# MoE tail rescheduled: early up-projections parked raw in SBUF, GELU as its own step, the BF16 staging buffer overlaid on the hidden buffer, six expert-weight slots, sum banks moved to psV

A Trainium2 kernel in raw Bass, reviewed for correctness before it was run.

## The reference

~~~python
import numpy as np
import jax
import jax.numpy as jnp
def _softmax(x, axis=-1):
    return jax.nn.softmax(x, axis=axis)
def _gelu(x):
    return jax.nn.gelu(x, approximate=True)
def _silu(x):
    return jax.nn.silu(x)
def _sigmoid(x):
    return jax.nn.sigmoid(x)
def _layernorm(x, axis=-1, eps=1e-05):
    m = jnp.mean(x, axis=axis, keepdims=True)
    v = jnp.var(x, axis=axis, keepdims=True)
    return (x - m) / jnp.sqrt(v + eps)
def _scatter_add(tgt, idx, src, axis=0):
    return tgt.at[idx].add(src)
def _segment_sum(src, seg, n):
    return jax.ops.segment_sum(src, seg, n)
kernel_name = 'mk_decoder_preln_d1_seqx_r8_bef544'
def setup_inputs(seed: int=0):
    np.random.seed(seed)
    _w = jnp.asarray
    def _rec_inputs():
        import jax
        import jax.numpy as jnp
        _rk = jax.random.key(seed)
        x = -0.0005207 + 1.001 * jax.random.normal(jax.random.fold_in(_rk, 1), (4, 256, 128), jnp.float32)
        _lenS = 256 - jax.random.randint(jax.random.fold_in(_rk, 7), (4,), 0, max(1, 256 // 4) + 1, jnp.int32)
        _lenS2 = 256 - jax.random.randint(jax.random.fold_in(_rk, 8), (4,), 0, max(1, 256 // 4) + 1, jnp.int32)
        _ctx_1024P = jax.random.normal(jax.random.fold_in(_rk, 11), (4, 16, 128), jnp.float32)
        _ctx_1024c = jax.random.dirichlet(jax.random.fold_in(_rk, 511), 0.3 * jnp.ones((16,), jnp.float32), (4, 256))
        _ctx_1024t = jnp.einsum('bsk,bkd->bsd', _ctx_1024c, _ctx_1024P)
        _ctx_1024t = _ctx_1024t * jax.lax.rsqrt(jnp.mean(jnp.square(_ctx_1024t)) + 1e-12) * 0.953939
        ctx_1024 = -1.39393e-06 + 0.999914 * (_ctx_1024t + 0.3 * jax.random.normal(jax.random.fold_in(_rk, 611), (4, 256, 128), jnp.float32))
        return (x, ctx_1024)
    x, ctx_1024 = _rec_inputs()
    def _L0_attn_setup():
        import math
        import jax, jax.numpy as jnp
        import numpy as np
        B, S, H = (2, 256, 128)
        NH = 16
        HD = H // NH
        THETA = 10000.0
        def _rope_cache(seq_len, head_dim, theta):
            inv_freq = 1.0 / theta ** (jnp.arange(0, head_dim, 2, dtype=jnp.float32) / head_dim)
            pos = jnp.arange(seq_len, dtype=jnp.float32)
            freqs = jnp.outer(pos, inv_freq)
            emb = jnp.concatenate([freqs, freqs], -1)
            return (jnp.cos(emb), jnp.sin(emb))
        def _apply_rotary(x, cos, sin):
            d = x.shape[-1] // 2
            x1, x2 = (x[..., :d], x[..., d:])
            rotated = jnp.concatenate([-x2, x1], -1)
            return x * cos + rotated * sin
        key = jax.random.key(seed)
        ks = jax.random.split(key, 5)
        scale = 1.0 / math.sqrt(H)
        return {'x': jax.random.normal(ks[0], (B, S, H), jnp.float32), 'Wq': jax.random.normal(ks[1], (H, H), jnp.float32) * scale, 'Wk': jax.random.normal(ks[2], (H, H), jnp.float32) * scale, 'Wv': jax.random.normal(ks[3], (H, H), jnp.float32) * scale, 'Wo': jax.random.normal(ks[4], (H, H), jnp.float32) * scale}
    _L0_attn_all = _L0_attn_setup()
    _L0_attn_in = {k: v for k, v in _L0_attn_all.items() if k in ('Wq', 'Wk', 'Wv', 'Wo')}
    del _L0_attn_all
    def _L0_xattn_setup():
        import jax, jax.numpy as jnp
        import numpy as np
        DIM = 128
        HEADS = 16
        HEAD_DIM = DIM // HEADS
        SCALE = HEAD_DIM ** (-0.5)
        key = jax.random.key(seed)
        ks = jax.random.split(key, 6)
        B, Nq, Nkv = (2, 128, 256)
        s = DIM ** (-0.5)
        return {'x': jax.random.normal(ks[0], (B, Nq, DIM), jnp.float32), 'mem': jax.random.normal(ks[1], (B, Nkv, DIM), jnp.float32), 'W_kv': jax.random.normal(ks[2], (DIM, 2 * DIM), jnp.float32) * s, 'W_q': jax.random.normal(ks[3], (DIM, DIM), jnp.float32) * s, 'W_proj': jax.random.normal(ks[4], (DIM, DIM), jnp.float32) * s, 'b_proj': jax.random.normal(ks[5], (DIM,), jnp.float32) * 0.01}
    _L0_xattn_all = _L0_xattn_setup()
    _L0_xattn_in = {k: v for k, v in _L0_xattn_all.items() if k in ('W_kv', 'W_q', 'W_proj', 'b_proj')}
    del _L0_xattn_all
    def _L0_ffn_setup():
        import jax, jax.numpy as jnp
        import numpy as np
        B, T, H = (8, 256, 128)
        F = 512
        E = 8
        TOP_K = 2
        key = jax.random.key(seed)
        ks = jax.random.split(key, 6)
        s_h = 1.0 / np.sqrt(H)
        s_f = 1.0 / np.sqrt(F)
        return {'hidden_states': jax.random.normal(ks[0], (B, T, H), dtype=jnp.float32), 'gate_w': jax.random.uniform(ks[1], (H, E), minval=-s_h, maxval=s_h, dtype=jnp.float32), 'w1': jax.random.uniform(ks[2], (E, H, F), minval=-s_h, maxval=s_h, dtype=jnp.float32), 'b1': jax.random.uniform(ks[3], (E, F), minval=-s_h, maxval=s_h, dtype=jnp.float32), 'w2': jax.random.uniform(ks[4], (E, F, H), minval=-s_f, maxval=s_f, dtype=jnp.float32), 'b2': jax.random.uniform(ks[5], (E, H), minval=-s_f, maxval=s_f, dtype=jnp.float32)}
    _L0_ffn_all = _L0_ffn_setup()
    _L0_ffn_in = {k: v for k, v in _L0_ffn_all.items() if k in ('gate_w', 'w1', 'b1', 'w2', 'b2')}
    del _L0_ffn_all
    return {'x': x, 'ctx_1024': ctx_1024, 'L0_attn_Wq': _L0_attn_in['Wq'], 'L0_attn_Wk': _L0_attn_in['Wk'], 'L0_attn_Wv': _L0_attn_in['Wv'], 'L0_attn_Wo': _L0_attn_in['Wo'], 'L0_xattn_W_kv': _L0_xattn_in['W_kv'], 'L0_xattn_W_q': _L0_xattn_in['W_q'], 'L0_xattn_W_proj': _L0_xattn_in['W_proj'], 'L0_xattn_b_proj': _L0_xattn_in['b_proj'], 'L0_ffn_gate_w': _L0_ffn_in['gate_w'], 'L0_ffn_w1': _L0_ffn_in['w1'], 'L0_ffn_b1': _L0_ffn_in['b1'], 'L0_ffn_w2': _L0_ffn_in['w2'], 'L0_ffn_b2': _L0_ffn_in['b2']}
def reference(x, ctx_1024, L0_attn_Wq, L0_attn_Wk, L0_attn_Wv, L0_attn_Wo, L0_xattn_W_kv, L0_xattn_W_q, L0_xattn_W_proj, L0_xattn_b_proj, L0_ffn_gate_w, L0_ffn_w1, L0_ffn_b1, L0_ffn_w2, L0_ffn_b2):
    import jax
    import jax.numpy as jnp
    def _L0_attn_ref(x, Wq, Wk, Wv, Wo):
        import math
        import jax, jax.numpy as jnp
        import numpy as np
        B, S, H = (2, 256, 128)
        NH = 16
        HD = H // NH
        THETA = 10000.0
        def _rope_cache(seq_len, head_dim, theta):
            inv_freq = 1.0 / theta ** (jnp.arange(0, head_dim, 2, dtype=jnp.float32) / head_dim)
            pos = jnp.arange(seq_len, dtype=jnp.float32)
            freqs = jnp.outer(pos, inv_freq)
            emb = jnp.concatenate([freqs, freqs], -1)
            return (jnp.cos(emb), jnp.sin(emb))
        def _apply_rotary(x, cos, sin):
            d = x.shape[-1] // 2
            x1, x2 = (x[..., :d], x[..., d:])
            rotated = jnp.concatenate([-x2, x1], -1)
            return x * cos + rotated * sin
        b, s, h = x.shape
        q = (x @ Wq.T).reshape(b, s, NH, HD).transpose(0, 2, 1, 3)
        k = (x @ Wk.T).reshape(b, s, NH, HD).transpose(0, 2, 1, 3)
        v = (x @ Wv.T).reshape(b, s, NH, HD).transpose(0, 2, 1, 3)
        cos, sin = _rope_cache(s, HD, THETA)
        q = _apply_rotary(q, cos, sin)
        k = _apply_rotary(k, cos, sin)
        scale = 1.0 / math.sqrt(HD)
        attn = jnp.einsum('bhqd,bhkd->bhqk', q, k) * scale
        causal = jnp.triu(jnp.ones((s, s), dtype=bool), k=1)
        attn = jnp.where(causal, -jnp.inf, attn)
        attn = jax.nn.softmax(attn, axis=-1)
        out = jnp.einsum('bhqk,bhkd->bhqd', attn, v)
        out = out.transpose(0, 2, 1, 3).reshape(b, s, h)
        return out @ Wo.T
    def _L0_xattn_ref(x, mem, W_kv, W_q, W_proj, b_proj):
        import jax, jax.numpy as jnp
        import numpy as np
        DIM = 128
        HEADS = 16
        HEAD_DIM = DIM // HEADS
        SCALE = HEAD_DIM ** (-0.5)
        B, Nkv, C = mem.shape
        Nq = x.shape[1]
        kv = (mem @ W_kv).reshape(B, Nkv, 2, HEADS, HEAD_DIM)
        k = kv[:, :, 0].transpose(0, 2, 1, 3)
        v = kv[:, :, 1].transpose(0, 2, 1, 3)
        q = (x @ W_q).reshape(B, Nq, HEADS, HEAD_DIM).transpose(0, 2, 1, 3)
        attn = jnp.einsum('bhqd,bhkd->bhqk', q, k) * SCALE
        attn = jax.nn.softmax(attn, axis=-1)
        out = jnp.einsum('bhqk,bhkd->bhqd', attn, v)
        out = out.transpose(0, 2, 1, 3).reshape(B, Nq, C)
        return out @ W_proj + b_proj
    def _L0_ffn_ref(hidden_states, gate_w, w1, b1, w2, b2):
        import jax, jax.numpy as jnp
        import numpy as np
        B, T, H = (8, 256, 128)
        F = 512
        E = 8
        TOP_K = 2
        b, t, h = hidden_states.shape
        seq_rep = hidden_states.mean(axis=1)
        router_logits = seq_rep @ gate_w
        probs = jax.nn.softmax(router_logits.astype(jnp.float32), axis=-1)
        top_w, top_i = jax.lax.top_k(probs, TOP_K)
        top_w = top_w / top_w.sum(axis=-1, keepdims=True)
        top_w = top_w.astype(hidden_states.dtype)
        combine = jnp.zeros((b, E), dtype=hidden_states.dtype)
        combine = combine.at[jnp.arange(b)[:, None], top_i].set(top_w)
        out = jnp.zeros_like(hidden_states)
        for e in range(E):
            hmid = jax.nn.gelu(jnp.einsum('bth,hf->btf', hidden_states, w1[e]) + b1[e], approximate=False)
            y = jnp.einsum('btf,fh->bth', hmid, w2[e]) + b2[e]
            out = out + combine[:, e][:, None, None] * y
        return out
    x = x + _L0_attn_ref(_layernorm(x, axis=-1), L0_attn_Wq, L0_attn_Wk, L0_attn_Wv, L0_attn_Wo)
    x = x + _L0_xattn_ref(_layernorm(x, axis=-1), ctx_1024, L0_xattn_W_kv, L0_xattn_W_q, L0_xattn_W_proj, L0_xattn_b_proj)
    x = x + _L0_ffn_ref(_layernorm(x, axis=-1), L0_ffn_gate_w, L0_ffn_w1, L0_ffn_b1, L0_ffn_w2, L0_ffn_b2)
    return x
_drawn_inputs = setup_inputs
def setup_inputs(seed=0):
    import zlib
    import numpy as np
    out = dict(_drawn_inputs(seed))
    spreads = {}
    factors = {'L0_xattn_b_proj': 5.532, 'L0_ffn_b1': 4.914, 'L0_ffn_b2': 3.775}
    for name, (base, spread) in spreads.items():
        noise = np.random.default_rng([zlib.crc32(name.encode()), seed]).standard_normal(out[name].shape)
        drawn = base * np.exp(spread * noise) if base else spread * noise
        out[name] = jnp.asarray(drawn.astype(out[name].dtype))
    for name, factor in factors.items():
        out[name] = (out[name] * factor).astype(out[name].dtype)
    return out
~~~

## The kernel before

This version passed the check below.

Parts that the change does not touch are left out, as marked.

~~~python
from contextlib import ExitStack
import concourse.bass as bass
from concourse import mybir
ALU = mybir.AluOpType
ACT = mybir.ActivationFunctionType
AX_X = mybir.AxisListType.X
F32 = mybir.dt.float32
BF16 = mybir.dt.bfloat16
U32 = mybir.dt.uint32
NB, S, D = 4, 256, 128
P = 128
NT = S // P
NH, HD = 16, 8
NG, GH = 4, 4
NE, TOPK, FF = 8, 2, 512
NC = FF // P
NPART = 3
ROWS = 96
MAXROW = 96
VW = 32
SCALE = float(HD) ** -0.5
EPS = 1e-5
UP_ALONE = 8
MASKED = -2.0 ** 100
FFN_HALVES = (-11, -3, 3, 10)
FFN_PACE = (2, 2, 2, 1)
LAG = 12
NJOB = 2 * NB
GRP_UNITS = (3, 4)
def plan():
    extra = {}
    def put(half, *step):
        extra.setdefault(half, []).append(step)
    start = [("ln_stats", 0, 0), ("ln_apply", 0, 0), ("ln_turn", 0, 0), ("ln_stats", 0, 1),
             ("ln_stats", 0, 2), ("ln_stats", 0, 3), ("ln_apply", 0, 1), ("init_stack", 0, 0), ("qk_self", 0, 0), ("ln_turn", 0, 1), ("constants", 0, 0), ("stack_write", 0, 0), ("stack_read", 0, 0),
             ("ln_apply", 0, 2), ("ln_apply", 0, 3), ("qk_self", 0, 1),
             ("ln_turn", 0, 2), ("ln_turn", 0, 3), ("ctx_turn", 1, 0), ("ctx_turn", 1, 1), ("ctx_turn", 1, 2),
             ("ctx_turn", 1, 3), ("init_v", 0, 0),
             ("init_stack", 0, 1), ("stack_write", 0, 1), ("stack_read", 0, 1), ("v_self", 0, 0), ("init_v", 0, 1)]
    for b in (2, 3):
        n = 8 * b - 16
        put(n + 1, "qk_self", 0, b)
        put(n + 7, "init_stack", 0, b)
        put(n + 9, "stack_write", 0, b)
        put(n + 11, "stack_read", 0, b)
        put(n + 13, "init_v", 0, b)
    for b in range(1, NB):
        put(8 * b + 1, "v_self", 0, b)
    for j in range(NJOB):
        s, b = divmod(j, NB)
        n = 2 * NG * j
        put(n + 2 * NG, "max_rows", s, b)
        m = n + LAG + 10
        put(m, "o_turn", s, b)
        put(m + 1, "o_back", s, b)
        put(m + 2, "o_proj", s, b)
        put(m + 2, "ln_stats", s + 1, b)
        put(m + 3, "ln_apply", s + 1, b)
        put(m + 4, "ln_turn", s + 1, b)
        if s == 0:
            put(m - 2, "k_cross", 1, b)
            put(m + 3, "stack_write_k", 1, b)
            put(m + 3, "v_cross", 1, b)
            put(m + 4, "stack_read_k", 1, b)
            put(m + 5, "q_cross", 1, b)
            put(m + 5, "stack_write", 1, b)
            put(m + 7, "stack_read", 1, b)
        else:
            put(m + 5, "route_mean", 2, b)
            put(m + 6, "route", 2, b)
            put(m + 7, "route_pick", 2, b)
    last = 2 * NG * NJOB + LAG
    for b, n in enumerate(FFN_HALVES):
        put(last + n, "moe_up", 0, b, 0)
        for q in range(1, 2 * TOPK):
            put(last + n + q * FFN_PACE[b] // 2, "moe_up", q // 2, b, q % 2)
            put(last + n + q * FFN_PACE[b] // 2, "moe_down", (q - 1) // 2, b, (q - 1) % 2)
        put(last + n + TOPK * FFN_PACE[b], "moe_down", TOPK - 1, b, 1)
        put(last + n + TOPK * FFN_PACE[b] + 1, "moe_out", 0, b)
    order = list(start)
    for half in range(last + 24):
        units = []
        for kind, m in (("scores_max", half), ("scores_exp", half - LAG)):
            n, h = divmod(m, 2)
            if 0 <= n < NJOB * NG:
                s, b = divmod(n // NG, NB)
                units += [(u - 2 * h, (kind, s, b, n % NG, u)) for u in range(2 * h, min(2 * h + 2, GRP_UNITS[s]))]
        order += [step for _, step in sorted(units, key=lambda unit: unit[0])]
        n, h = divmod(half - LAG - 2, 2)
        if 0 <= n < NJOB * NG:
            order.append(("values", *divmod(n // NG, NB), n % NG, h))
        order += extra.get(half, [])
    uses = {"ln_turn": 1, "qk_self": 2, "v_self": 1, "ctx_turn": 1, "k_cross": 1, "v_cross": 1, "q_cross": 1,
            "max_rows": 1, "o_turn": 2, "o_back": 1, "o_proj": 1, "route": 1}
    count, total, steps = [0, 0], 0, []
    a_unit = b_unit = 0
    norms = {}
    for kind, s, b, *g in order:
        misc = []
        for _ in range(uses.get(kind, 0)):
# ... lines 101 to 103 left out
            total += 1
        st = dict(kind=kind, s=s, b=b, g=g[0] if g else 0, u=g[1] if len(g) > 1 else 0, misc=misc, unit=0, norm=norms.get(kind, 0))
        if kind == "scores_max":
            st["unit"] = a_unit
# ... lines 108 to 112 left out
        steps.append(st)
    return steps, a_unit, b_unit
def a_units_until(job):
    return sum(NG * GRP_UNITS[j // NB] for j in range(job + 1))
def b_units_until(group):
    return sum(GRP_UNITS[n // (NG * NB)] for n in range(group + 1))
def build(nc, x, ctx_in, w_self, w_cross, b_proj, rope, gate_w, w1_biases, w2, out):
    steps, a_total, b_total = plan()
    use = {(st["kind"], st["s"], st["b"]): st["misc"] for st in steps if st["misc"]}
    scratch = nc.dram_tensor("scratch", [2, NB, 2, NPART, P, S], BF16).ap()
    with ExitStack() as ctx:
        def sb(name, shape, dt=F32):
            return ctx.enter_context(nc.sbuf_tensor(name, shape, dt))
        def sem(name):
            return ctx.enter_context(nc.semaphore(name))
        def sems(name, n=NB):
            return [sem(f"{name}{i}") for i in range(n)]
        res = sb("res", [P, NB, NT, D])
        ctx_tok = sb("ctx_tok", [P, NB, NT, D])
        wS = sb("wS", [P, 6, D])
        wC = sb("wC", [P, 4, D])
        gate_sb = sb("gate_sb", [P, NE])
        rope_sb = sb("rope_sb", [P, 2, S])
        bproj = sb("bproj", [P, D])
        ident = sb("ident", [P, P])
        ident16 = sb("ident16", [P, P], BF16)
        mask16 = sb("mask16", [P, GH, P], BF16)
        mask16T = sb("mask16T", [P, GH, P], BF16)
        ones = sb("ones", [P, P])
        neg_half = sb("neg_half", [P, NT])
        euler = sb("euler", [P, NE])
        stats = sb("stats", [P, NB, NT, 6])
        mv = sb("mv", [P, NB, NT, 2])
        rstd = sb("rstd", [P, NB, NT])
        xn = sb("xn", [P, NB, NT, D])
        xnT = sb("xnT", [P, NB, S])
        ctxT = sb("ctxT", [P, NB, S])
        rot = sb("rot", [P, 2, 2, 2, S])
        kc = sb("kc", [P, 2, S])
        parts = sb("parts", [P, NB, 2, NPART, S], BF16)
        stackQ = sb("stackQ", [MAXROW + 2, NB, NH, S], BF16)
        stackK = sb("stackK", [MAXROW + 2, NB, NH, S], BF16)
        V = sb("V", [P, NB, NT, NH, VW])
        negmax = sb("negmax", [P, NB, NH, NT])
        maxT = sb("maxT", [NT * NH, NB, 2, P], BF16)
        E = sb("E", [P, 3, GH, NT, S])
        oT = sb("oT", [P, 2, NG, S])
        rden = sb("rden", [P, 2, NT, NH])
        oN = sb("oN", [P, 2, NT, D])
        oNT = sb("oNT", [P, 2, S])
        seqsum = sb("seqsum", [P, NB, 1])
        small = sb("small", [P, NB, 8, NE])
        top_i = sb("top_i", [P, NB, NE], U32)
        b2row = sb("b2row", [1, NB, TOPK, D])
        NW = 4
        w1s = sb("w1s", [P, NW, FF + NC])
        w2s = sb("w2s", [P, NW, NC, D])
        hid = sb("hid", [P, 2, NC, S])
        psA = ctx.enter_context(nc.psum_tensor("psA", [P, 2, 512], F32))
        psB = ctx.enter_context(nc.psum_tensor("psB", [P, 2, 512], F32))
        psV = ctx.enter_context(nc.psum_tensor("psV", [P, 2, 512], F32))
        psM = ctx.enter_context(nc.psum_tensor("psM", [P, 2, 512], F32))
        def up_bank(q):
            if q < UP_ALONE:
                return psA[:, 0]
            return (psA[:, 0], psA[:, 1], psB[:, 0], psB[:, 1])[(q - UP_ALONE) % 4]
        def sum_bank(b):
            return psA[:, 1] if 2 * TOPK * b < UP_ALONE else psV[:, b % 2]
        x_in, ctx_loaded = sems("x_in"), sem("ctx_loaded")
        wS_in, wC_in, rope_in = sem("wS_in"), sem("wC_in"), sem("rope_in")
        gate_in, bproj_in = sem("gate_in"), sem("bproj_in")
        ones_set, ident_set, consts, stack_init, v_init = sem("ones_set"), sem("ident_set"), sem("consts"), sems("stack_init"), sem("v_init")
        misc_full, misc_taken = sems("misc_full", 2), sems("misc_taken", 2)
        var_ready, rstd_ready, xn_ready = sem("var_ready"), sem("rstd_ready"), sem("xn_ready")
        parts_self, parts_k, parts_q = sems("parts_self"), sems("parts_k"), sems("parts_q")
        scr_q, scr_k, part_written = sems("scr_q"), sems("scr_k"), sems("part_written", NB * NPART)
        q_in, k_in, maxrow_in = sems("q_in"), sems("k_in"), sems("maxrow_in")
        a_full, a_taken = sem("a_full"), sem("a_taken")
        b_full, b_taken = sem("b_full"), sem("b_taken")
        v_full, v_taken = sem("v_full"), sem("v_taken")
        oN_ready = sem("oN_ready")
        probs_ready = sem("probs_ready")
        seqrep, bias_added = sem("seqrep"), sem("bias_added")
        chosen, weights_ready = sem("chosen"), sem("weights_ready")
        b2_in, b2_scaled = sems("b2_in"), sem("b2_scaled")
        w1_in, w2_in, w2_scaled = sems("w1_in", NW), sems("w2_in", NW), sem("w2_scaled")
        up_full, gelu_done, down_done = sem("up_full"), sem("gelu_done"), sem("down_done")
        y_taken = sem("y_taken")
        stored = sem("stored")
        dve_own, pool_own, act_own = sem("dve_own"), sem("pool_own"), sem("act_own")
        block = ctx.enter_context(nc.Block())
        @block.sync
        def _(sp):
            for b in range(NB):
                sp.dma_start(res[:, b], x[b].rearrange("(t p) d -> p t d", p=P)).then_inc(x_in[b], 16)
                if b == 0:
                    sp.dma_start(wS[:, :, :], w_self).then_inc(wS_in, 16)
                    sp.dma_start(rope_sb[:, :, :], rope).then_inc(rope_in, 16)
            sp.dma_start(ctx_tok[:, :, :, :],
                         ctx_in.rearrange("b (t p) d -> p (b t) d", p=P)).then_inc(ctx_loaded, 16)
            sp.dma_start(wC[:, :, :], w_cross).then_inc(wC_in, 16)
            sp.dma_start(gate_sb[:, :], gate_w).then_inc(gate_in, 16)
            sp.dma_start(bproj[:, :], b_proj.partition_broadcast(P)).then_inc(bproj_in, 16)
            def write_parts(s, b, which, done):
                sp.dma_start(scratch[s, b, which].rearrange("i p t -> p i t"), parts[:, b, which]).then_inc(done, 16)
            def write_both(b, i):
                sp.dma_start(scratch[0, b, :, i].rearrange("w p t -> p w t"), parts[:, b, :, i]).then_inc(part_written[b * NPART + i], 16)
            def read_q(s, b, i):
                r = i * NPART * HD
                src = scratch[s, b, 0, i]
                thrice = bass.AP(src.tensor, src.offset, [[0, NPART], [NH * S, HD], [1, NH * S]])
                sp.dma_start(stackQ[r:r + NPART * HD, b], thrice).then_inc(q_in[b], 16)
            def read_k(s, b):
                for i in range(NPART):
                    r = i * NPART * HD
                    sp.dma_start(stackK[r:r + NPART * HD, b],
                                 scratch[s, b, 1].rearrange("i (d h) t -> (i d) h t", h=NH)).then_inc(k_in[b], 16)
            for st in steps:
                kind, s, b = st["kind"], st["s"], st["b"]
                if kind == "stack_write" and s == 0:
                    for i in range(NPART):
                        sp.wait_ge(parts_self[b], i + 1)
                        write_both(b, i)
                if kind == "stack_read" and s == 0:
                    sp.wait_ge(stack_init[b], 2)
                    for i in range(NPART - 1):
                        sp.wait_ge(part_written[b * NPART + i], 16)
                        read_q(s, b, i)
                    sp.wait_ge(part_written[b * NPART + NPART - 1], 16)
                    read_k(s, b)
                    read_q(s, b, NPART - 1)
                if kind == "stack_write_k":
                    sp.wait_ge(parts_k[b], NPART)
                    write_parts(s, b, 1, scr_k[b])
                if kind == "stack_read_k":
                    sp.wait_ge(b_full, b_units_until(NG * (b + 1) - 1))
                    sp.wait_ge(scr_k[b], 16)
                    read_k(s, b)
                if kind == "stack_write" and s == 1:
                    sp.wait_ge(parts_q[b], 1)
                    write_parts(s, b, 0, scr_q[b])
                if kind == "stack_read" and s == 1:
                    sp.wait_ge(scr_q[b], 16)
                    for i in range(NPART):
                        read_q(s, b, i)
                if kind == "max_rows":
# ... lines 259 to 262 left out
                if kind == "route_pick":
                    sp.wait_ge(chosen, b + 1)
                    for k in range(TOPK):
                        n = b * TOPK + k
                        e = sp.value_load(top_i[0:1, b, k:k + 1], min_val=0, max_val=NE - 1)
                        if n >= NW:
                            sp.wait_ge(down_done, 2 * (n - NW + 1))
                        sp.dma_start(w1s[:, n % NW, :],
                                     w1_biases[bass.ds(e, 1), 0:P].rearrange("e p f -> p (e f)")).then_inc(w1_in[n % NW], 16)
                        sp.dma_start(w2s[:, n % NW, :, :],
                                     w2[bass.ds(e, 1), 0:FF].rearrange("e (c p) d -> p (e c) d", p=P)).then_inc(w2_in[n % NW], 16)
                        sp.dma_start(b2row[:, b, k, :],
                                     w2[bass.ds(e, 1), FF:FF + 1].rearrange("e o d -> (e o) d")).then_inc(b2_in[b], 16)
                if kind == "moe_out":
                    sp.wait_ge(y_taken, b + 1)
                    sp.dma_start(out[b].rearrange("(t p) d -> p t d", p=P), res[:, b]).then_inc(stored, 16)
            sp.wait_ge(stored, 16 * NB)
        @block.gpsimd
        def _(pool):
            own = [0]
            def then(ins):
                own[0] += 1
                ins.then_inc(pool_own, 1)
                pool.wait_ge(pool_own, own[0])
            def split(src, dst, ready):
                pool.tensor_copy(dst[:, :, 0], src).then_inc(ready, 1)
                pool.wait_ge(ready, 1)
                then(pool.tensor_tensor(src, src, dst[:, :, 0], ALU.subtract))
                pool.tensor_copy(dst[:, :, 1], src).then_inc(ready, 1)
                pool.wait_ge(ready, 2)
                pool.tensor_tensor(dst[:, :, 2], src, dst[:, :, 1], ALU.subtract).then_inc(ready, 1)
            def constants():
                pool.memset(euler[:, :], 2.718281828459045).then_inc(consts, 1)
# ... lines 296 to 319 left out
            for st in steps:
# ... lines 321 to 351 left out
                if kind == "moe_up" and s == 0 and g == 0:
                    pool.wait_ge(weights_ready, b + 1)
                    pool.wait_ge(b2_in[b], 16 * TOPK)
                    for k in range(TOPK):
                        pool.tensor_scalar(b2row[:, b, k], b2row[:, b, k], small[0:1, b, 6, k:k + 1], None,
                                           ALU.mult).then_inc(b2_scaled, 1)
        @block.vector
        def _(dve):
            own = [0]
            def then(ins):
                own[0] += 1
                ins.then_inc(dve_own, 1)
                dve.wait_ge(dve_own, own[0])
            def split(src, dst, ready):
                dve.tensor_copy(dst[:, :, 0], src).then_inc(ready, 1)
                dve.wait_ge(ready, 1)
                then(dve.tensor_tensor(src, src, dst[:, :, 0], ALU.subtract))
                dve.tensor_copy(dst[:, :, 1], src).then_inc(ready, 1)
                dve.wait_ge(ready, 2)
                dve.tensor_tensor(dst[:, :, 2], src, dst[:, :, 1], ALU.subtract).then_inc(ready, 1)
            for st in steps:
                kind, s, b, g, misc, unit = st["kind"], st["s"], st["b"], st["g"], st["misc"], st["unit"]
# ... lines 374 to 404 left out
                if kind == "q_cross":
                    bank, k = misc[0]
                    dve.wait_ge(misc_full[bank], k)
                    qq, dst = rot[:, b % 2, 0, 0], parts[:, b, 0]
                    then(dve.tensor_copy(dst[:, 0], psM[:, bank, 0:S]))
                    dve.tensor_tensor(qq, psM[:, bank, 0:S], dst[:, 0], ALU.subtract).then_inc(misc_taken[bank], 1)
# ... lines 411 to 413 left out
                if kind == "scores_max":
                    u, bank = st["u"], unit % 2
                    dve.wait_ge(a_full, unit + 1)
                    if s == 0 and u == 0:
                        h, nh, t = g * GH, GH, 0
                    elif s == 0:
                        h, nh, t = g * GH + 2 * (u - 1), 2, 1
                    else:
                        h, nh, t = g * GH + 2 * (u % 2), 2, u // 2
                    dve.tensor_reduce(negmax[:, b, h:h + nh, t], psA[:, bank].rearrange("p (h k) -> p h k", h=nh),
                                      AX_X, ALU.max, negate=True).then_inc(a_taken, 1)
                if kind == "max_rows":
# ... lines 426 to 432 left out
                if kind == "o_turn":
                    for t, (bank, k) in enumerate(misc):
                        dve.wait_ge(misc_full[bank], k)
                        o = psM[:, bank].rearrange("p (h c) -> p h c", c=VW)
# ... lines 437 to 457 left out
                    then(dve.tensor_reduce(v[:, 3, 0:1], psM[:, bank, 0:NE], AX_X, ALU.max))
                    dve.tensor_scalar(v[:, 0], psM[:, bank, 0:NE], v[:, 3, 0:1], None,
                                      ALU.subtract).then_inc(misc_taken[bank], 1)
                if kind == "route_pick":
                    v = small[:, b]
                    dve.wait_ge(probs_ready, b + 1)
                    then(dve.max(v[:, 4], v[:, 1]))
                    dve.max_index(top_i[:, b, :], v[:, 4], v[:, 1]).then_inc(chosen, 1)
                    then(dve.tensor_tensor(v[:, 5, 0:1], v[:, 4, 0:1], v[:, 4, 1:2], ALU.add))
                    then(dve.reciprocal(v[:, 5, 1:2], v[:, 5, 0:1]))
                    dve.tensor_scalar(v[:, 6, 0:TOPK], v[:, 4, 0:TOPK], v[:, 5, 1:2], None,
                                      ALU.mult).then_inc(weights_ready, 1)
                    dve.wait_ge(weights_ready, b + 1)
                if kind == "moe_up" and g == 0:
                    n = b * TOPK + s
                    dve.wait_ge(w2_in[n % NW], 16 * (n // NW + 1))
                    dve.tensor_scalar(w2s[:, n % NW], w2s[:, n % NW], small[:, b, 6, s:s + 1], None,
                                      ALU.mult).then_inc(w2_scaled, 1)
                if kind == "moe_out":
                    dve.wait_ge(down_done, 2 * TOPK * (b + 1))
                    dve.tensor_tensor(res[:, b], res[:, b], sum_bank(b)[:, 0:S].rearrange("p (t d) -> p t d", t=NT),
                                      ALU.add).then_inc(y_taken, 1)
        @block.scalar
        def _(act):
            for st in steps:
                kind, s, b, g, misc, unit = st["kind"], st["s"], st["b"], st["g"], st["misc"], st["unit"]
                job = s * NB + b
                if kind == "ln_turn":
                    bank, k = misc[0]
                    act.wait_ge(misc_full[bank], k)
                    if s < 2:
                        act.activation(xnT[:, b, :], psM[:, bank, 0:S], ACT.Copy).then_inc(misc_taken[bank], 1)
                    else:
                        act.activation(xnT[:, b, :], psM[:, bank, 0:S], ACT.Copy,
                                       accum_out=seqsum[:, b, 0:1]).then_inc(misc_taken[bank], 1)
                if kind == "ctx_turn":
                    bank, k = misc[0]
                    act.wait_ge(misc_full[bank], k)
                    act.activation(ctxT[:, b, :], psM[:, bank, 0:S], ACT.Copy).then_inc(misc_taken[bank], 1)
                if kind in ("v_self", "v_cross"):
                    bank, k = misc[0]
                    act.wait_ge(misc_full[bank], k)
                    if kind == "v_self":
                        act.wait_ge(v_init, b + 1)
                    else:
                        act.wait_ge(v_full, NG * (b + 1))
                    act.activation(V[:, b, :, :, 0:HD],
                                   psM[:, bank, 0:S].rearrange("p (t h d) -> p t h d", t=NT, h=NH),
                                   ACT.Copy).then_inc(misc_taken[bank], 1)
                if kind == "k_cross":
                    bank, k = misc[0]
                    act.wait_ge(misc_full[bank], k)
                    if b >= 2:
                        act.wait_ge(parts_k[b - 2], NPART)
                    act.activation(kc[:, b % 2], psM[:, bank, 0:S], ACT.Copy).then_inc(misc_taken[bank], 1)
                if kind == "scores_exp":
                    grp = job * NG + g
                    u, bank = st["u"], unit % 2
                    if grp >= 3 and u == 0:
                        act.wait_ge(v_full, grp - 2)
                    act.wait_ge(b_full, unit + 1)
                    if s == 0 and u < 2:
                        dst = E[:, grp % 3, 2 * u:2 * u + 2, 0, :]
                    elif s == 0:
                        dst = E[:, grp % 3, :, 1, P:S]
                    else:
                        dst = E[:, grp % 3, 2 * (u % 2):2 * (u % 2) + 2, u // 2, :]
                    act.activation(dst, psB[:, bank].rearrange("p (h q) -> p h q", h=dst.shape[1]), ACT.Exp,
                                   scale=SCALE).then_inc(b_taken, 1)
                if kind == "values" and st["u"] == 1:
                    grp = job * NG + g
                    act.wait_ge(v_full, grp + 1)
                    if g == 0 and job >= 2:
                        for bank, k in use[("o_turn", *divmod(job - 2, NB))]:
                            act.wait_ge(misc_full[bank], k)
                    act.activation(oT[:, job % 2, g, :], psV[:, grp % 2, 0:S], ACT.Copy).then_inc(v_taken, 1)
                if kind == "o_back":
                    bank, k = misc[0]
                    act.wait_ge(misc_full[bank], k)
                    act.activation(oNT[:, job % 2, :], psM[:, bank, 0:S], ACT.Copy).then_inc(misc_taken[bank], 1)
                if kind == "moe_up":
                    n = b * TOPK + s
                    q = 2 * n + g
                    if q >= 4:
                        act.wait_ge(down_done, q - 3)
                    act.wait_ge(w1_in[n % NW], 16 * (n // NW + 1))
                    act.wait_ge(up_full, q + 1)
                    for c in range(2):
                        act.activation(hid[:, n % 2, 2 * g + c, :], up_bank(q)[:, c * S:(c + 1) * S], ACT.Gelu,
                                       bias=w1s[:, n % NW, FF + 2 * g + c:FF + 2 * g + c + 1]).then_inc(gelu_done, 1)
        @block.tensor
        def _(pe):
            def misc_free(bank, k):
                if k > 1:
                    pe.wait_ge(misc_taken[bank], k - 1)
            def taken(kind, s, b):
                for bank, k in use[(kind, s, b)]:
                    pe.wait_ge(misc_taken[bank], k)
            def turn(src, bank):
                for t in range(NT):
                    last = pe.transpose(psM[:, bank, t * P:(t + 1) * P], src[:, t, :], ident[:, :])
                return last
            for st in steps:
                kind, s, b, g, misc, unit = st["kind"], st["s"], st["b"], st["g"], st["misc"], st["unit"]
                job = s * NB + b
                for bank, k in misc[:1]:
                    misc_free(bank, k)
                bank, k = misc[0] if misc else (0, 0)
                if kind == "ln_turn":
                    if s == 0 and b == 0:
                        pe.wait_ge(ident_set, 1)
                    pe.wait_ge(xn_ready, st["norm"] + 1)
                    turn(xn[:, b], bank).then_inc(misc_full[bank], 1)
                if kind == "qk_self":
                    if b == 0:
                        pe.wait_ge(wS_in, 16)
                    taken("ln_turn", 0, b)
                    for i, (bank, k) in enumerate(misc):
                        misc_free(bank, k)
                        for a in range(2):
# ... lines 578 to 604 left out
                if kind == "scores_max":
                    u, bank = st["u"], unit % 2
                    if unit == 0:
                        pe.wait_ge(consts, 4)
                    if g == 0 and u == 0:
                        pe.wait_ge(q_in[b], 16 * NPART * (s + 1))
                        pe.wait_ge(k_in[b], 16 * NPART * (s + 1))
                    if unit >= 2:
                        pe.wait_ge(a_taken, unit - 1)
# ... lines 614 to 631 left out
                if kind == "scores_exp":
                    u, bank = st["u"], unit % 2
                    if g == 0 and u == 0:
                        pe.wait_ge(maxrow_in[b], 32 * (s + 1))
                    if unit >= 2:
                        pe.wait_ge(b_taken, unit - 1)
                    if s == 0 and u < 2:
                        heads, t, q0 = range(g * GH + 2 * u, g * GH + 2 * u + 2), 0, 0
                    elif s == 0:
                        heads, t, q0 = range(g * GH, (g + 1) * GH), 1, P
                    else:
                        heads, t, q0 = range(g * GH + 2 * (u % 2), g * GH + 2 * (u % 2) + 2), u // 2, 0
                    n = S - q0
                    for i, h in enumerate(heads):
                        last = pe.matmul(psB[:, bank, i * n:(i + 1) * n], stackK[:, b, h, t * P:(t + 1) * P],
                                         stackQ[:, b, h, q0:S], start=(s == 1 or i == 0), stop=(s == 1),
                                         skip_group_check=True)
                    if s == 0:
                        blocks = psB[:, bank].rearrange("p (h q) -> p h q", h=len(heads))[:, :, 0:P]
                        last = pe.matmul(blocks, ident16[:, :], mask16T[:, 0:len(heads), :], start=False, stop=True,
                                         skip_group_check=True)
                    last.then_inc(b_full, 1)
                if kind == "values":
                    grp, t = job * NG + g, st["u"]
                    if t == 0:
                        if grp >= 2:
                            pe.wait_ge(v_taken, grp - 1)
                        if g == 0:
                            taken("v_self" if s == 0 else "v_cross", s, b)
                        pe.wait_ge(b_taken, b_units_until(grp))
                    q0 = P if s == 0 and t == 1 else 0
                    for i in range(GH):
                        last = pe.matmul(psV[i * VW:(i + 1) * VW, grp % 2, q0:S], V[:, b, t, g * GH + i, :],
                                         E[:, grp % 3, i, t, q0:S], start=(t == 0), stop=(t == 1),
                                         skip_group_check=True, tile_position=(0, i * VW))
                    if t == 1:
                        last.then_inc(v_full, 1)
                if kind == "o_turn":
                    pe.wait_ge(v_taken, NG * (job + 1))
                    for t, (bank, k) in enumerate(misc):
                        misc_free(bank, k)
                        for i in range(NG):
                            last = pe.transpose(psM[:, bank, i * P:(i + 1) * P], oT[:, job % 2, i, t * P:(t + 1) * P],
                                                ident[:, :])
# ... lines 676 to 679 left out
                if kind == "o_proj":
                    taken("o_back", s, b)
                    w = wS[:, 5, :] if s == 0 else wC[:, 3, :]
                    for t in range(NT):
                        last = pe.matmul(psM[:, bank, t * P:(t + 1) * P], oNT[:, job % 2, t * P:(t + 1) * P], w,
                                         start=True, stop=True)
                    last.then_inc(misc_full[bank], 1)
                if kind == "route":
                    if b == 0:
                        pe.wait_ge(gate_in, 16)
                    pe.wait_ge(seqrep, b + 1)
                    pe.matmul(psM[:, bank, 0:NE], xn[:, b, 0, :], gate_sb[:, :], start=True,
                              stop=True).then_inc(misc_full[bank], 1)
                if kind == "moe_up":
                    n = b * TOPK + s
                    q = 2 * n + g
                    if q == 0:
                        taken("ln_turn", 2, b)
                        pe.wait_ge(a_taken, a_total)
                    elif q <= UP_ALONE:
                        pe.wait_ge(gelu_done, 2 * q)
                    elif q == UP_ALONE + 1:
                        pe.wait_ge(y_taken, UP_ALONE // (2 * TOPK))
                    elif q < UP_ALONE + 4:
                        pe.wait_ge(b_taken, b_total)
                    else:
                        pe.wait_ge(gelu_done, 2 * (q - 3))
                    if s == 0 and g == 0 and b > 0:
                        taken("ln_turn", 2, b)
                    pe.wait_ge(w1_in[n % NW], 16 * (n // NW + 1))
                    for c in range(2):
                        last = pe.matmul(up_bank(q)[:, c * S:(c + 1) * S],
                                         w1s[:, n % NW, (2 * g + c) * P:(2 * g + c + 1) * P], xnT[:, b, :],
                                         start=True, stop=True)
                    last.then_inc(up_full, 1)
                if kind == "moe_down":
                    n = b * TOPK + s
                    q = 2 * n + g
                    y = sum_bank(b)
                    if s == 0 and g == 0:
                        if 2 * TOPK * b < UP_ALONE:
                            if b > 0:
                                pe.wait_ge(y_taken, b)
                        else:
                            pe.wait_ge(v_taken, NJOB * NG)
                        pe.wait_ge(b2_scaled, TOPK * (b + 1))
                        for t in range(NT):
                            for k in range(TOPK):
                                pe.matmul(y[:, t * P:(t + 1) * P], ones[0:1, :], b2row[:, b, k, :],
                                          start=(t == 0 and k == 0), stop=False, skip_group_check=True)
                    pe.wait_ge(w2_scaled, n + 1)
                    for c in range(2 * g, 2 * g + 2):
                        pe.wait_ge(gelu_done, NC * n + c + 1)
                        for t in range(NT):
                            last = pe.matmul(y[:, t * P:(t + 1) * P], hid[:, n % 2, c, t * P:(t + 1) * P],
                                             w2s[:, n % NW, c, :], start=False,
                                             stop=(s == TOPK - 1 and c == NC - 1), skip_group_check=True)
                    last.then_inc(down_done, 1)
ONES16 = 1.0 + 0x3F80 * 2.0 ** -23
def kernel(x, ctx_1024, L0_attn_Wq, L0_attn_Wk, L0_attn_Wv, L0_attn_Wo, L0_xattn_W_kv, L0_xattn_W_q,
           L0_xattn_W_proj, L0_xattn_b_proj, L0_ffn_gate_w, L0_ffn_w1, L0_ffn_b1, L0_ffn_w2, L0_ffn_b2):
    import numpy as np
    import concourse.bacc as bacc
# ... lines 743 to 755 left out
    rope = np.stack([np.repeat(np.cos(angle), NH, axis=0), np.repeat(np.sin(angle) * sign, NH, axis=0)], axis=1)
    b1_chunks = np.asarray(L0_ffn_b1).reshape(NE, NC, P).transpose(0, 2, 1)
    w1_biases = np.concatenate([np.asarray(L0_ffn_w1), b1_chunks], axis=2)
    w2_bias = np.concatenate([np.asarray(L0_ffn_w2), np.asarray(L0_ffn_b2)[:, None]], axis=1)
# ... lines 760 to 766 left out
    args = [nc.dram_tensor(k, v.shape, mybir.dt.from_np(v.dtype), kind="ExternalInput").ap() for k, v in arrays.items()]
    out = nc.dram_tensor("out_dram", (NB, S, D), F32, kind="ExternalOutput").ap()
    build(nc, *args, out)
    r = run(nc, [arrays], core_ids=[0])
    return r.results[0]["out_dram"]
~~~

## The change

With the change, the FFN up-projections of the first two batches still start while attention is running. VectorE moves their raw results from the two `psA` banks into `hid`, and ScalarE applies GELU later, in place, once the exponentials are finished. To pay for four hidden slots and six weight slots, `parts` becomes a BF16 view of `hid[:, 0:3]`, since it is no longer needed when the FFN begins. A hand-written table, `FFN_STEPS`, sets the order of up, GELU and down steps, and all down-projection sums go to `psV`.

~~~diff
--- before.py
+++ after.py
@@ -19,12 +19,14 @@
 MAXROW = 96
 VW = 32
 SCALE = float(HD) ** -0.5
 EPS = 1e-5
-UP_ALONE = 8
+NHID = 4
+UP_EARLY = 8
 MASKED = -2.0 ** 100
-FFN_HALVES = (-11, -3, 3, 10)
-FFN_PACE = (2, 2, 2, 1)
+FFN_STEPS = ((-11, "u0"), (-10, "u1"), (-9, "u2"), (-8, "u3"), (-4, "u4"), (-3, "u5"), (-2, "u6"), (-1, "u7"),
+             (0, "g0 g1"), (1, "g2 g3"), (2, "d0 d1 g4 g5"), (3, "d2 d3 g6 g7"), (4, "d4 d5"), (5, "u8 d6 d7"),
+             (6, "u9 u10 d8"), (7, "u11 d9"), (8, "d10"), (9, "d11"), (10, "u12 u13 d12 u14 d13 u15 d14 d15"))
 LAG = 12
 NJOB = 2 * NB
 GRP_UNITS = (3, 4)
 def plan():
@@ -69,15 +71,16 @@
             put(m + 5, "route_mean", 2, b)
             put(m + 6, "route", 2, b)
             put(m + 7, "route_pick", 2, b)
     last = 2 * NG * NJOB + LAG
-    for b, n in enumerate(FFN_HALVES):
-        put(last + n, "moe_up", 0, b, 0)
-        for q in range(1, 2 * TOPK):
-            put(last + n + q * FFN_PACE[b] // 2, "moe_up", q // 2, b, q % 2)
-            put(last + n + q * FFN_PACE[b] // 2, "moe_down", (q - 1) // 2, b, (q - 1) % 2)
-        put(last + n + TOPK * FFN_PACE[b], "moe_down", TOPK - 1, b, 1)
-        put(last + n + TOPK * FFN_PACE[b] + 1, "moe_out", 0, b)
+    for half, names in FFN_STEPS:
+        for name in names.split():
+            q = int(name[1:])
+            b, r = divmod(q, 2 * TOPK)
+            kind = {"u": "moe_up", "g": "moe_gelu", "d": "moe_down"}[name[0]]
+            put(last + half, kind, r // 2, b, r % 2)
+            if kind == "moe_down" and r == 2 * TOPK - 1:
+                put(last + half, "moe_out", 0, b)
     order = list(start)
     for half in range(last + 24):
         units = []
         for kind, m in (("scores_max", half), ("scores_exp", half - LAG)):
@@ -148,9 +151,11 @@
         xnT = sb("xnT", [P, NB, S])
         ctxT = sb("ctxT", [P, NB, S])
         rot = sb("rot", [P, 2, 2, 2, S])
         kc = sb("kc", [P, 2, S])
-        parts = sb("parts", [P, NB, 2, NPART, S], BF16)
+        hid = sb("hid", [P, NHID, NC, S])
+        parts = hid[:, 0:3].rearrange("p n c t -> p (n c t)").bitcast(BF16).rearrange(
+            "p (b w i t) -> p b w i t", b=NB, w=2, i=NPART)
         stackQ = sb("stackQ", [MAXROW + 2, NB, NH, S], BF16)
         stackK = sb("stackK", [MAXROW + 2, NB, NH, S], BF16)
         V = sb("V", [P, NB, NT, NH, VW])
         negmax = sb("negmax", [P, NB, NH, NT])
@@ -163,22 +168,21 @@
         seqsum = sb("seqsum", [P, NB, 1])
         small = sb("small", [P, NB, 8, NE])
         top_i = sb("top_i", [P, NB, NE], U32)
         b2row = sb("b2row", [1, NB, TOPK, D])
-        NW = 4
+        NW = 6
         w1s = sb("w1s", [P, NW, FF + NC])
         w2s = sb("w2s", [P, NW, NC, D])
-        hid = sb("hid", [P, 2, NC, S])
         psA = ctx.enter_context(nc.psum_tensor("psA", [P, 2, 512], F32))
         psB = ctx.enter_context(nc.psum_tensor("psB", [P, 2, 512], F32))
         psV = ctx.enter_context(nc.psum_tensor("psV", [P, 2, 512], F32))
         psM = ctx.enter_context(nc.psum_tensor("psM", [P, 2, 512], F32))
         def up_bank(q):
-            if q < UP_ALONE:
-                return psA[:, 0]
-            return (psA[:, 0], psA[:, 1], psB[:, 0], psB[:, 1])[(q - UP_ALONE) % 4]
+            if q < UP_EARLY:
+                return psA[:, q % 2]
+            return (psA[:, 0], psA[:, 1], psB[:, 0], psB[:, 1])[(q - UP_EARLY) % 4]
         def sum_bank(b):
-            return psA[:, 1] if 2 * TOPK * b < UP_ALONE else psV[:, b % 2]
+            return psV[:, b % 2]
         x_in, ctx_loaded = sems("x_in"), sem("ctx_loaded")
         wS_in, wC_in, rope_in = sem("wS_in"), sem("wC_in"), sem("rope_in")
         gate_in, bproj_in = sem("gate_in"), sem("bproj_in")
         ones_set, ident_set, consts, stack_init, v_init = sem("ones_set"), sem("ident_set"), sem("consts"), sems("stack_init"), sem("v_init")
@@ -196,9 +200,9 @@
         chosen, weights_ready = sem("chosen"), sem("weights_ready")
         b2_in, b2_scaled = sems("b2_in"), sem("b2_scaled")
         w1_in, w2_in, w2_scaled = sems("w1_in", NW), sems("w2_in", NW), sem("w2_scaled")
         up_full, gelu_done, down_done = sem("up_full"), sem("gelu_done"), sem("down_done")
-        y_taken = sem("y_taken")
+        up_taken, y_taken = sem("up_taken"), sem("y_taken")
         stored = sem("stored")
         dve_own, pool_own, act_own = sem("dve_own"), sem("pool_own"), sem("act_own")
         block = ctx.enter_context(nc.Block())
         @block.sync
@@ -472,8 +476,18 @@
                     n = b * TOPK + s
                     dve.wait_ge(w2_in[n % NW], 16 * (n // NW + 1))
                     dve.tensor_scalar(w2s[:, n % NW], w2s[:, n % NW], small[:, b, 6, s:s + 1], None,
                                       ALU.mult).then_inc(w2_scaled, 1)
+                if kind == "moe_up" and 2 * (b * TOPK + s) + g < UP_EARLY:
+                    n = b * TOPK + s
+                    q = 2 * n + g
+                    if q == 0:
+                        for i in range(NB):
+                            dve.wait_ge(scr_q[i], 16)
+                            dve.wait_ge(scr_k[i], 16)
+                    dve.wait_ge(up_full, q + 1)
+                    dve.tensor_copy(hid[:, n % NHID, 2 * g:2 * g + 2, :],
+                                    up_bank(q).rearrange("p (c t) -> p c t", c=2)).then_inc(up_taken, 1)
                 if kind == "moe_out":
                     dve.wait_ge(down_done, 2 * TOPK * (b + 1))
                     dve.tensor_tensor(res[:, b], res[:, b], sum_bank(b)[:, 0:S].rearrange("p (t d) -> p t d", t=NT),
                                       ALU.add).then_inc(y_taken, 1)
@@ -534,17 +548,23 @@
                 if kind == "o_back":
                     bank, k = misc[0]
                     act.wait_ge(misc_full[bank], k)
                     act.activation(oNT[:, job % 2, :], psM[:, bank, 0:S], ACT.Copy).then_inc(misc_taken[bank], 1)
-                if kind == "moe_up":
+                if kind in ("moe_up", "moe_gelu"):
                     n = b * TOPK + s
                     q = 2 * n + g
-                    if q >= 4:
-                        act.wait_ge(down_done, q - 3)
+                    h = hid[:, n % NHID]
                     act.wait_ge(w1_in[n % NW], 16 * (n // NW + 1))
-                    act.wait_ge(up_full, q + 1)
+                    if kind == "moe_gelu":
+                        act.wait_ge(up_taken, q + 1)
+                    elif q >= UP_EARLY:
+                        act.wait_ge(up_full, q + 1)
+                        act.wait_ge(down_done, q - 2 * NHID + 1)
                     for c in range(2):
-                        act.activation(hid[:, n % 2, 2 * g + c, :], up_bank(q)[:, c * S:(c + 1) * S], ACT.Gelu,
+                        if kind == "moe_up" and q < UP_EARLY:
+                            break
+                        src = h[:, 2 * g + c, :] if kind == "moe_gelu" else up_bank(q)[:, c * S:(c + 1) * S]
+                        act.activation(h[:, 2 * g + c, :], src, ACT.Gelu,
                                        bias=w1s[:, n % NW, FF + 2 * g + c:FF + 2 * g + c + 1]).then_inc(gelu_done, 1)
         @block.tensor
         def _(pe):
             def misc_free(bank, k):
@@ -695,15 +715,13 @@
                     q = 2 * n + g
                     if q == 0:
                         taken("ln_turn", 2, b)
                         pe.wait_ge(a_taken, a_total)
-                    elif q <= UP_ALONE:
-                        pe.wait_ge(gelu_done, 2 * q)
-                    elif q == UP_ALONE + 1:
-                        pe.wait_ge(y_taken, UP_ALONE // (2 * TOPK))
-                    elif q < UP_ALONE + 4:
+                    elif 2 <= q < UP_EARLY + 2:
+                        pe.wait_ge(up_taken, q - 1)
+                    elif UP_EARLY + 2 <= q < UP_EARLY + 4:
                         pe.wait_ge(b_taken, b_total)
-                    else:
+                    elif q >= UP_EARLY + 4:
                         pe.wait_ge(gelu_done, 2 * (q - 3))
                     if s == 0 and g == 0 and b > 0:
                         taken("ln_turn", 2, b)
                     pe.wait_ge(w1_in[n % NW], 16 * (n // NW + 1))
@@ -716,13 +734,12 @@
                     n = b * TOPK + s
                     q = 2 * n + g
                     y = sum_bank(b)
                     if s == 0 and g == 0:
-                        if 2 * TOPK * b < UP_ALONE:
-                            if b > 0:
-                                pe.wait_ge(y_taken, b)
+                        if b < 2:
+                            pe.wait_ge(v_taken, NJOB * NG - 1 + b)
                         else:
-                            pe.wait_ge(v_taken, NJOB * NG)
+                            pe.wait_ge(y_taken, b - 1)
                         pe.wait_ge(b2_scaled, TOPK * (b + 1))
                         for t in range(NT):
                             for k in range(TOPK):
                                 pe.matmul(y[:, t * P:(t + 1) * P], ones[0:1, :], b2row[:, b, k, :],
~~~

## The check

The check is the build for the chip, then a run in the instruction-level simulator with its race detector on. The run must end, and the outputs must be finite and agree with the reference within bounds. The ways it can end:

A. it passes
B. a data race: two accesses to the same memory (SBUF, PSUM or DRAM) that nothing orders, a PSUM bank conflict among them
C. a semaphore race: a wait that different increments can meet, or an increment or clear that is not ordered with a wait and can change what the wait sees
D. deadlock or hang: instructions wait on each other for ever, whether the build finds the cycle, the simulator stops, or the run times out
E. NaN or inf turns up in an output or on the way
F. wrong values: finite, but they differ from the reference by more than the check allows
G. a read of memory that was never written or still holds another tile's data, or an access out of bounds
H. the build refuses the kernel: no space, an operand or instruction that the hardware rules do not allow, or a check of the builder such as low-precision accumulation
I. the chip stops the program with an error

## The review, before the run

**`parts` over `hid` (largest risk).** Three hid slots hold 3·4·256 F32 = 6144 BF16 elements, exactly NB·2·NPART·S. The last readers of `parts` are the cross-attention DMAs, which signal `scr_k[b]` and `scr_q[b]`. SP issues them no later than half 51. Each of these semaphores receives only one 16, because the self stage uses `part_written`.

Before its first write to `hid`, VectorE waits on all eight (`dve.wait_ge(scr_q[i], 16)` and `dve.wait_ge(scr_k[i], 16)`). SP had already waited on `part_written` and `parts_k`/`parts_q` before issuing those DMAs, so the earlier `parts` writes and self-stage reads are ordered transitively. ScalarE and PE reach `hid` only through `up_taken` and `gelu_done`.

**Up banks.** For q<8 the bank is `psA[:, q % 2]`.
- q=0 waits `a_taken, a_total`, which frees both banks, so q=1 needs no wait of its own.
- q=2..9 wait `up_taken ≥ q-1`, so q-2 has been copied out. q=8 needs 7 (copy of q=6) and q=9 needs 8 (copy of q=7).
- q=10 and 11 use `psB` after `b_total`.
- q=12..15 wait `gelu_done ≥ 2(q-3)`. For q=12 that is 18, meaning GELUs 0..8. ScalarE runs g0..g7 and then u8 onwards, so the count matches q order.

PE and the reader are never in one bank together.

**Sum banks.** `sum_bank(b)` is `psV[:, b % 2]`.
- b=0 waits `v_taken ≥ 31`; group 30 is the last user of bank 0.
- b=1 waits 32, for group 31 in bank 1.
- b=2 and 3 wait `y_taken ≥ 1` and `≥ 2`, the reads of b=0 and b=1.

The last `values` step is at half 77 and d0 is at 78, so no attention group is open. Only the first bias matmul has `start`. The t=1 columns then find cleared bits and overwrite, which agrees with the zero-region rule in the Trainium skill's "PSUM — Partial Sum Buffer".

**Reuse of `hid`.** Slot n%4 is rewritten from q=8. The wait `down_done ≥ q-7` gives 1 for q=8 (d0 read that half-slot) and 8 for q=15 (d7). Downs run in order 0..15. PE waits `gelu_done ≥ 4n+c+1`, with two increments per q. In-place GELU waits `up_taken ≥ q+1`.

**Weight slots.** With NW=6, n=0..5 load freely. n=6 and 7 wait `down_done ≥ 2` and `≥ 4`, which cover the PE reads, the ScalarE bias reads (through `gelu_done`) and the scaling by VectorE. The thresholds `16*(n//NW+1)` give 32 for the second fills.

**Deadlock.** All engines walk one step list, so it is enough that each producer sits at an earlier step, or at the same step with no cycle of waits inside it. With last=76, `route_pick` is at 61, 69, 77, 85 and the first ups are at 65, 72, 81, 86. The FFN-norm `ln_turn` steps are at 58, 66, 74, 82. u8 at 81 needs d0 at 78. d8 at 82 needs `moe_out` 0 at 79. d12 needs `moe_out` 1 at 81. SP at 85 needs d0..d3, at 78 and 79. At half 85 `route_pick` precedes d11 and `moe_out` 2. No wait points forward.

**Semaphore races.** `up_taken`, `gelu_done`, `down_done`, `y_taken` and `v_taken` each have one producing engine that works in order.

**Space.** The SBUF tensors add up to about 210,000 bytes per partition. The skill's "SBUF — State Buffer" leaves about 208 KiB (212,992) usable, so this fits with under 3 KB to spare. PSUM is unchanged at eight banks.

**Shapes and numerics.** The copy is [P,2,256] on both sides. The raw value stays F32 and the bias is still added inside the GELU activation, so the arithmetic is unchanged. `r//2` and `r%2` reproduce the old (s, g). Every byte of `hid` is written before it is read.

**Least trusted place.** The `rearrange`/`bitcast`/`rearrange` chain must scale the partition step from 4096 F32 to 8192 BF16, and it must be accepted on a slice. The merged dimensions are contiguous and the offset is zero, so it should be. The narrow SBUF margin comes second.

Chances: A 88%, B 4%, C 1%, D 2%, E 0.5%, F 1%, G 0.5%, H 2.5%, I 0.5%.

Forecast: A

## The result

The version gave wrong values.

~~~text
output 0 (4, 256, 128): relative error 1.237e-01 (under 2e-2 is asked for); farthest at (3, 189, 77): -2.5770184993743896 for -1.7195595502853394
~~~

## The repair

A later version passed the same check. Against the failing version:

~~~diff
--- before.py
+++ after.py
@@ -742,19 +742,19 @@
                         pe.wait_ge(b2_scaled, TOPK * (b + 1))
                         for t in range(NT):
                             for k in range(TOPK):
                                 pe.matmul(y[:, t * P:(t + 1) * P], ones[0:1, :], b2row[:, b, k, :],
                                           start=(t == 0 and k == 0), stop=False, skip_group_check=True)
                     pe.wait_ge(w2_scaled, n + 1)
                     for c in range(2 * g, 2 * g + 2):
                         pe.wait_ge(gelu_done, NC * n + c + 1)
                         for t in range(NT):
-                            last = pe.matmul(y[:, t * P:(t + 1) * P], hid[:, n % 2, c, t * P:(t + 1) * P],
+                            last = pe.matmul(y[:, t * P:(t + 1) * P], hid[:, n % NHID, c, t * P:(t + 1) * P],
                                              w2s[:, n % NW, c, :], start=False,
                                              stop=(s == TOPK - 1 and c == NC - 1), skip_group_check=True)
                     last.then_inc(down_done, 1)
 ONES16 = 1.0 + 0x3F80 * 2.0 ** -23
 def kernel(x, ctx_1024, L0_attn_Wq, L0_attn_Wk, L0_attn_Wv, L0_attn_Wo, L0_xattn_W_kv, L0_xattn_W_q,
            L0_xattn_W_proj, L0_xattn_b_proj, L0_ffn_gate_w, L0_ffn_w1, L0_ffn_b1, L0_ffn_w2, L0_ffn_b2):
     import numpy as np
     import concourse.bacc as bacc
     from concourse.bass_utils import run_bass_kernel_spmd as run
~~~

## Why

The fault is a slot index that two engines no longer share. Each expert slot is numbered `n = b * TOPK + s`, running 0 to 7. The change gives `hid` four slots and uses the new modulus in both writers. VectorE copies into `hid[:, n % NHID, 2 * g:2 * g + 2, :]`, and ScalarE works on `h = hid[:, n % NHID]`.

The reader, `moe_down` on TensorE, kept the old two-slot form: `hid[:, n % 2, c, t * P:(t + 1) * P]`. That line does not appear in the diff. It stands in the listing of the kernel before the change, where `hid` had two slots and the line was right.

With NHID = 4 the slots compare as follows:

| n | batch | slot written | slot read | hidden values found |
|---|---|---|---|---|
| 0, 1 | 0 | 0, 1 | 0, 1 | its own |
| 2, 3 | 1 | 2, 3 | 0, 1 | n = 0, 1 (batch 0) |
| 4, 5 | 2 | 0, 1 | 0, 1 | its own |
| 6, 7 | 3 | 2, 3 | 0, 1 | n = 4, 5 (batch 2) |

Slots 2 and 3 are never read by a down-projection. Batches 1 and 3 multiply their own scaled `w2s` by another batch's GELU output. The residual and the b2 term remain correct. The result is therefore finite and partly right, which fits a relative error of 1.237e-01 rather than garbage. The reported worst point, (3, 189, 77), lies in a batch that this table marks as wrong.

No race accompanies it. The reads d4 to d7 find slots 0 and 1 still holding n = 0 and 1. The overwriting GELUs of q = 8 to 11 wait on `act.wait_ge(up_full, q + 1)`. TensorE makes each of those increments after the reads in question:
- d4 and d5 stand in half 4 of `FFN_STEPS`, before u8 in half 5.
- d6 and d7 follow u8 in half 5, before u9 and u10 in half 6.
- u11 follows in half 7.

For n = 6 and 7, slots 0 and 1 have no later writer at all. The wait `pe.wait_ge(gelu_done, NC * n + c + 1)` is met and implies that the older slot is finished too. It counts GELUs and says nothing about which address holds them. Every byte read had been written, so there is no NaN either.

The repair changes one expression, `n % 2` to `n % NHID`. It makes the reader's slot equal the writers' for all eight n, so it cures the fault at its source. It also gives `act.wait_ge(down_done, q - 2 * NHID + 1)` its intended meaning: d(q-8) really has read the half-slot that q overwrites.

Everything else the change introduced is unchanged in the passing version. That covers the `parts` view over `hid`, six weight slots, the `psA` and `psV` bank choices, the `up_taken` and `y_taken` waits and the order in `FFN_STEPS`. None of them caused this failure.

The message gives one number and one point, not an error per batch. That batches 0 and 2 came out right and batch 1 wrong is derived from the code; no per-batch comparison is shown.

## On a chip

A chip would most likely give the same wrong values without an error, because the matmul reads a valid, written and ordered address that holds another batch's data. This rests on the code; no chip run is shown.

## The review in hindsight

The step that went wrong is "Reuse of `hid`. Slot n%4 is rewritten from q=8. The wait `down_done ≥ q-7` gives 1 for q=8 (d0 read that half-slot) and 8 for q=15 (d7)." It assumed that d(q) reads slot n%4, as the two writers do. Only the semaphore counts on the reader's side were checked: "PE waits `gelu_done ≥ 4n+c+1`". The operand beside that wait was never read against the new slot count.

The line was visible. In the listing before the change, the last matmul of `moe_down` reads `hid[:, n % 2, c, t * P:(t + 1) * P]`, and the last hunk of the diff stops at the bias matmul, just short of it. Searching that listing for every use of `hid[` finds the ScalarE GELU and this matmul. The diff changes only the first of them. Putting in n = 2 gives a write to slot 2 and a read from slot 0.

The statement "Every byte of `hid` is written before it is read" holds, but it does not show that the right bytes are read. The counts for banks, weight slots and the `parts` overlay were sound and remained in the passing version. F was given 1%.

## What to carry to other kernels

When a change alters the number of slots in a rotating buffer, list every access to that buffer in the whole kernel, unchanged lines included, and check that writers and readers use the same modulus. Put in the first index at which the old and new modulus differ; here that was n = 2. Correct semaphore counts, a quiet race detector and fully written memory do not show that the reader addresses the slot its wait was meant for.
